# A change to a kernel

A Trainium2 kernel in Tile. Each change is traced through the code before it is run; then its result is given, and at the end why.

## The inputs

From the reference program:

~~~python
kernel_name = 'mk_gnn_resnorm_d1_gnn_160_9e9229'
def setup_inputs(seed: int = 0):
    np.random.seed(seed)
    _w = jnp.asarray
    def _rec_inputs():
        import jax
        import jax.numpy as jnp
        _gk = jax.random.key(seed)
        x = -1.686e-05 + 1 * jax.random.normal(jax.random.fold_in(_gk, 1), (50000, 160), jnp.float32)
        _s = jax.random.randint(jax.random.fold_in(_gk, 2), (800000,), 0, 50000, jnp.int32)
        _d = jax.random.randint(jax.random.fold_in(_gk, 3), (800000,), 0, 50000, jnp.int32)
        _loop = jnp.arange(50000, dtype=jnp.int32)
        src = jnp.concatenate([_s, _d, _loop])
        dst = jnp.concatenate([_d, _s, _loop])
        _o = jnp.argsort(dst, stable=True)
        src = src[_o]
        dst = dst[_o]
        edge_attr_4 = (-0.000107899 + 1.00008 * jax.random.normal(jax.random.fold_in(_gk, 11), (1650000, 4), jnp.float32))
        return x, src, dst, edge_attr_4
    x, src, dst, edge_attr_4 = _rec_inputs()
    def _L0_gnn_setup():
        import jax, jax.numpy as jnp
        import numpy as np
        N, E = (50000, 800000)
        MUL0, MUL1 = (64, 32)
        D = MUL0 + 3 * MUL1
        INV3 = float(1.0 / np.sqrt(3.0))
        INV6 = float(1.0 / np.sqrt(6.0))
        C0 = float(1.0 / np.sqrt(MUL0 + MUL1))
        C1 = float(np.sqrt(3.0 / (MUL0 + 2 * MUL1)))
        LIN_S = float(1.0 / np.sqrt(MUL0))
        LIN_V = float(1.0 / np.sqrt(MUL1))
        key = jax.random.key(seed)
        ks = jax.random.split(key, 10)
        x = jax.random.normal(ks[0], (N, D), dtype=jnp.float32)
        sh = jax.random.normal(ks[1], (E, 4), dtype=jnp.float32)
        edge_index = jax.random.randint(ks[2], (2, E), 0, N, dtype=jnp.int64)
        W1 = jax.random.normal(ks[3], (MUL0, MUL0), dtype=jnp.float32)
        W2 = jax.random.normal(ks[4], (MUL1, MUL0), dtype=jnp.float32)
        W3 = jax.random.normal(ks[5], (MUL0, MUL1), dtype=jnp.float32)
        W4 = jax.random.normal(ks[6], (MUL1, MUL1), dtype=jnp.float32)
        W5 = jax.random.normal(ks[7], (MUL1, MUL1), dtype=jnp.float32)
        Ws = jax.random.normal(ks[8], (MUL0, MUL0), dtype=jnp.float32)
        Wv = jax.random.normal(ks[9], (MUL1, MUL1), dtype=jnp.float32)
        return {'x': x, 'sh': sh, 'W1': W1, 'W2': W2, 'W3': W3, 'W4': W4, 'W5': W5, 'Ws': Ws, 'Wv': Wv, 'edge_index': edge_index}
    _L0_gnn_all = _L0_gnn_setup()
    _L0_gnn_in = {k: v for k, v in _L0_gnn_all.items() if k in ('W1', 'W2', 'W3', 'W4', 'W5', 'Ws', 'Wv', )}
    del _L0_gnn_all
    return {
        "x": x,
        "src": src,
        "dst": dst,
        "edge_attr_4": edge_attr_4,
        "L0_gnn_W1": _L0_gnn_in["W1"],
        "L0_gnn_W2": _L0_gnn_in["W2"],
        "L0_gnn_W3": _L0_gnn_in["W3"],
        "L0_gnn_W4": _L0_gnn_in["W4"],
        "L0_gnn_W5": _L0_gnn_in["W5"],
        "L0_gnn_Ws": _L0_gnn_in["Ws"],
        "L0_gnn_Wv": _L0_gnn_in["Wv"],
    }
~~~

## The kernel

This version passes the check below. Parts that the changes do not touch are left out, as marked.

~~~python
import math
from collections import deque
from contextlib import ExitStack
from functools import partial
import concourse.bass as bass
import concourse.tile as tile
from concourse import mybir
from concourse._compat import with_exitstack
from concourse.bass import ds
from concourse.masks import make_identity
F32 = mybir.dt.float32
I32 = mybir.dt.int32
BF16 = mybir.dt.bfloat16
U8 = mybir.dt.uint8
AF = mybir.ActivationFunctionType
ALU = mybir.AluOpType
AX = mybir.AxisListType
ET = mybir.EngineType
PSUM = bass.MemoryType.PSUM
LANDED = mybir.DependencyInfo(mybir.DependencyClass.Sync, mybir.DependencyReason.DATA)
P = 128
MUL0, MUL1 = 64, 32
D = MUL0 + 3 * MUL1
NK = 4
EPS = 1e-5
HALF = 0.5
# ... lines 27 to 30 left out
LIN_S = 1.0 / math.sqrt(MUL0)
LIN_V = 1.0 / math.sqrt(MUL1)
W = 32
QG = P // W
FB = P // NK
ND = D // FB
PG = 3
SG = 21
HEAD = 63
BP = 2
SB = 4
RP = 128
RS = 16
KM = 31
AHEAD = 3
SUMS = 3
# ... lines 47 to 50 left out
    nb = n_nodes // nblk
# ... lines 52 to 57 left out
    row = group * P + math.floor(per_unit * group * (1 - n_nodes / n_edges))
    assert row * n_nodes / n_edges + 5 * math.sqrt(row * n_nodes / n_edges / 16) < KM
    far = math.ceil(6 * math.sqrt(n_edges) / 2 * n_nodes / n_edges) + 2
    rows = math.ceil((n_edges - eh) / row) + 2
# ... lines 62 to 66 left out
def tile_gnn_resnorm(ctx: ExitStack, tc: tile.TileContext, x, src, dst, attr, W1, W2, W3, W4, W5, Ws, Wv, out, n_edges):
    nc = tc.nc
    N = x.shape[0]
    NBLK, NB, GA, G, NU, NG, L, NH, NR, FAR = plan(N, n_edges)
    EH = NH * G * P
    degree = n_edges / N
    const = ctx.enter_context(tc.tile_pool(name="const", bufs=1))
    dram = ctx.enter_context(tc.tile_pool(name="dram", bufs=1, space=bass.MemoryType.DRAM))
    ident = const.tile([P, P], F32, name="ident")
    make_identity(nc, ident)
    eps_t = const.tile([P, 1], F32, name="eps_t")
    nc.gpsimd.memset(eps_t, EPS * HALF * HALF)
    slots = const.tile([P, P], F32, name="slots")
    nc.gpsimd.iota(slots, pattern=[[1, P]], base=0, channel_multiplier=0, allow_small_or_imprecise_dtypes=True)
    BVd = dram.tile([D, NK * D], F32, name="BVd")
    BWk = const.tile([P, ND, D], F32, name="BWk")
    more = const.tile([1, 2], I32, name="more")
# ... lines 84 to 86 left out
    def weights(wp, psum):
        BS = wp.tile([MUL0, NK, D], F32, name="BS")
        BV = wp.tile([MUL1, 3, NK, D], F32, name="BV")
# ... lines 90 to 92 left out
        for name, w in (("W1", W1), ("W2", W2), ("W3", W3), ("W4", W4), ("W5", W5), ("Ws", Ws), ("Wv", Wv)):
            wsb[name] = wp.tile(list(w.shape), F32, name=name)
            nc.scalar.dma_start(wsb[name], w)
        def product(a, b):
            ra, ca = wsb[a].shape
            cb = wsb[b].shape[1]
            pt = psum.tile([ca, ra], F32, name="pt", tag="misc")
            nc.tensor.transpose(pt, wsb[a], ident[:ra, :ra])
            at = wp.tile([ca, ra], F32, name=f"{a}T")
            nc.vector.tensor_copy(at, pt)
            pp = psum.tile([ra, cb], F32, name="pp", tag="misc")
            nc.tensor.matmul(pp, at, wsb[b], start=True, stop=True)
            return pp
        def vec(rows, i):
            return rows[:, MUL0:D].rearrange("p (w i) -> p w i", i=3)[:, :, i]
        pp = product("W1", "Ws")
# ... lines 109 to 127 left out
    def norm1(pool, ph, xt, n):
        y = pool.tile([P, D], F32, name="y")
        nc.vector.scalar_tensor_tensor(y[:n], ph, 0.0, xt, op0=ALU.max, op1=ALU.add)
        st = pool.tile([P, 6], F32, name="st")
        nc.vector.bn_stats(st[:n], y[:n])
        mv = pool.tile([P, 2], F32, name="mv")
        nc.vector.bn_aggr(mv[:n], st[:n])
        return y, mv
    def norm2(pool, mv, n):
        rstd = pool.tile([P, 1], F32, name="rstd")
        nc.scalar.activation(rstd[:n], mv[:n, 1:2], AF.Sqrt, bias=eps_t[:n])
        return rstd
    def norm3(o, y, mv, rstd, n):
        nc.vector.reciprocal(rstd[:n], rstd[:n])
        nc.vector.tensor_scalar(o[:n], y[:n], mv[:n, 0:1], rstd[:n], op0=ALU.subtract, op1=ALU.mult)
        return o
    def near(g):
        p = g * G * P
        return p / degree if p <= EH else EH / degree + (p - EH) / (degree - 1)
    nblocks = math.ceil(N / P)
    S = SB * P
# ... lines 149 to 154 left out
    NSC = math.ceil(NG / SG)
# ... lines 156 to 161 left out
    NSEG = seg_of[-1] + 1
    assert seg_of == sorted(seg_of) and set(seg_of) == set(range(NSEG)) and NSEG * S >= nblocks * P
    TW = max(h - k * S for h, k in zip(high, seg_of)) + W
    first_of = [seg_of.index(k) for k in range(NSEG)]
    last_of = [max(g for g in range(NG) if low[g] < (b + 1) * P) for b in range(nblocks)]
    with tc.tile_pool(name="once", bufs=1) as once, tc.tile_pool(name="raw", bufs=2) as rawp, \
            tc.tile_pool(name="idx", bufs=2) as idxp, tc.tile_pool(name="rows", bufs=4) as rowp, \
            tc.tile_pool(name="hots", bufs=1) as hotp, tc.tile_pool(name="ops", bufs=AHEAD + 1) as op, tc.tile_pool(name="sums", bufs=2) as sump, \
            tc.tile_pool(name="ring", bufs=2) as ringp, tc.tile_pool(name="node", bufs=6) as np_, \
            tc.tile_pool(name="ahead", bufs=6) as aheadp, \
            tc.tile_pool(name="psC", bufs=1, space=PSUM) as psC, tc.tile_pool(name="psK", bufs=1, space=PSUM) as psK, \
            tc.tile_pool(name="psP", bufs=1, space=PSUM) as psP, tc.tile_pool(name="psA", bufs=SUMS, space=PSUM) as psA, \
            tc.tile_pool(name="psM", bufs=1, space=PSUM) as psM, ExitStack() as later_pools:
        spotp, ownp = (later_pools.enter_context(tc.tile_pool(name=name, bufs=bufs))
                       for name, bufs in (("spot", 3), ("own", 2)))
        extremes = once.tile([P, 2, NSC], F32, name="extremes")
        count_ = once.tile([1, SG], F32, name="count")
        nc.gpsimd.iota(count_, pattern=[[1, SG]], base=0, channel_multiplier=0, allow_small_or_imprecise_dtypes=True)
        dev = once.tile([1, SG], F32, name="dev")
        nc.vector.memset(dev, 0.0)
        bank = psC.tile([P, 4, P], F32, name="bank")
        slotsP = bank[:, 0, :]
        nc.vector.tensor_copy(slotsP, slots)
        shareP, sumP = bank[:, 3, 64:64 + NK], bank[:, 3, 96:96 + BP * P // W]
        dq = nc.sync
        begun = []
        def load(s):
            g0 = s * SG
            ng = min(NG, g0 + SG) - g0
            u0, f0 = (g0 * G, g0) if s + 1 < NSC else ((g0 + ng) * G - P, g0 + ng - W)
            at = (g0 * G - u0, g0 - f0, ng)
            def fetch(to, what, c):
                rows = what.rearrange("(u i q) -> i u q", u=P, i=NK)
                dq.dma_start(to, rows)
            def fetch_first(to, what, c):
                firsts = what.rearrange("(g q) -> g q", g=W)[:, 0:1]
                with nc.allow_non_contiguous_dma(reason="one number of each group"):
                    dq.dma_start(to, firsts.unsqueeze(0).to_broadcast([NK, W, 1]))
            if g0 >= NH:
                C = 2 + NK
                if s * SG > NH:
                    f0 = g0 + ng - W
                    at = (at[0], g0 - f0, ng)
                p0, q0 = u0 * P - EH, f0 * G * P - EH
                r6 = rawp.tile([P, NK * W * C], F32, name="raw").rearrange("p (b e c) -> p b e c", b=NK, e=W)
                fd = rawp.tile([P, 1], F32, name="fd")
                fetch_first(fd, edges[0, q0 * C + 1:(q0 + W * G * P) * C + 1], C)
                fetch(r6.rearrange("p b e c -> p b (e c)"), edges[0, p0 * C:(p0 + P * P) * C], C)
                return s, at, None, None, fd, r6[:, :, :, 0:2].rearrange("p b e c -> p c b e"), r6[:, :, :, 2:]
            e, f = slice(u0 * P, (u0 + P) * P), slice(f0 * G * P, (f0 + W) * G * P)
            raw = rawp.tile([P, NK * W * (2 + NK)], F32, name="raw")
            ri = raw.bitcast(I32)[:, :2 * NK * W].rearrange("p (c b e) -> p c b e", c=2, b=NK)
            ra = raw[:, 2 * NK * W:].rearrange("p (b e k) -> p b e k", b=NK, e=W)
            fi = rawp.tile([P, 1], I32, name="fi")
            fetch(ri[:, 0], src1[e].rearrange("e o -> (e o)"), 1)
            fetch(ri[:, 1], dst1[e].rearrange("e o -> (e o)"), 1)
            fetch_first(fi, dst1[f].rearrange("e o -> (e o)"), 1)
            fetch(ra.rearrange("p b e k -> p b (e k)"), attr[e].rearrange("e k -> (e k)"), NK)
            return s, at, ri, fi, None, None, ra
        def cast(loaded):
            s, at, ri, fi, fd, ef, af = loaded
            if ri is not None:
                ef = rawp.tile([P, 2, NK, W], F32, name="rf")
                fd = rawp.tile([P, 1], F32, name="ff")
                if s == 0:
                    nc.vector.tensor_copy(ef[:, 0], ri[:, 0])
                nc.scalar.copy(fd, fi)
                begun.append(nc.scalar.copy(ef[:, 1:], ri[:, 1:]) if s == 0 else nc.scalar.copy(ef, ri))
            return s, at, fd, ef, af
        sources = [once.tile([P, P], I32, name=f"sources{i}") for i in range(2)]
        def clip_sources(s, n, us):
            si = sources[s % 2]
            begun.append(nc.vector.tensor_scalar(si[:, :n], bank[:, 1, us], 0.0, float(N - 1), op0=ALU.max, op1=ALU.min))
            tc.declare_no_dep(begun[-1].ins, group=f"gathered{s % 2}", reason="VectorE has turned the sums of their rows")
            return si
        def turned(a, b):
            return bank[:, 1 + a:1 + b, :].rearrange("p c (l b) -> p c b l", b=NK)
        spot_of, spots_of, ring = {}, {}, {}
        def aim(s, ng, baseB):
# ... lines 241 to 243 left out
            center = idxp.tile([1, SG], I32, name="center")
            nc.vector.tensor_scalar(center, count_, each, near(g0) + (gs.start - g0) * each, op0=ALU.mult, op1=ALU.add)
            to = idxp.tile([1, SG], F32, name="to")
            nc.vector.scalar_tensor_tensor(to[:, :ng], center[:, :ng], float(-off), baseB[0:1, :ng], op0=ALU.add, op1=ALU.max)
            nc.vector.scalar_tensor_tensor(to[:, :ng], center[:, :ng], float(off), to[:, :ng], op0=ALU.add, op1=ALU.min)
            off_ = idxp.tile([1, SG], F32, name="off_")
            nc.vector.tensor_tensor(off_[:, :ng], baseB[0:1, :ng], to[:, :ng], op=ALU.not_equal)
            nc.vector.tensor_tensor(dev[:, :ng], dev[:, :ng], off_[:, :ng], op=ALU.add)
            spot = spotp.tile([1, SG], I32, name="spot")
# ... lines 253 to 257 left out
        def find(g):
            if g not in spot_of:
                s, u = g // SG, g % SG
                n = min(math.ceil(SG / 2), SG - u, NG - g)
                _, v = nc.values_load_multi_w_load_instructions(
                    spots_of[s][0:1, u:u + n], engines=[ET.DVE], min_val=0, max_val=TW - W,
                    skip_runtime_bounds_check_because="held within bounds")
                for i in range(n):
                    k = seg_of[g + i]
                    spot_of[g + i] = nc.s_assert_within(v[i], low[g + i] - k * S, high[g + i] - k * S,
                                                        skip_runtime_bounds_check_because="held within bounds")
            return spot_of.pop(g)
        def place(cast_):
# ... lines 271 to 277 left out
            baseB = idxp.tile([P, W], F32, name="baseB")
# ... lines 279 to 286 left out
            pk = psK.tile([P, NK, P], F32, name="pk")
# ... lines 288 to 291 left out
            rel = idxp.tile([P, P], F32, name="rel")
# ... lines 293 to 299 left out
        def gather(s, placed, u, n):
            xg = rowp.tile([P, PG * G, D], F32, name="xg")
            for j in range(n):
                tc.add_to_no_dep_group(f"gathered{s % 2}", nc.gpsimd.indirect_dma_start(
                    out=xg[:, j, :], out_offset=None, in_=x,
                    in_offset=bass.IndirectOffsetOnAxis(ap=placed[0][:, u + j:u + j + 1], axis=0)).ins)
            return [xg[:, j, :] for j in range(n)]
        def spread(placed, u, n):
            si, rel, pk = placed
            hot = hotp.tile([P, PG * G, W], F32, name="hot")
            nc.vector.tensor_tensor(hot[:, :n], slotsP[:, 0:W].unsqueeze(1).to_broadcast([P, n, W]),
                                    rel[:, u:u + n].unsqueeze(2).to_broadcast([P, n, W]), op=ALU.is_equal)
            ha = op.tile([P, PG * G, NK, W], F32, name="ha")
            nc.vector.tensor_tensor(ha[:, :n], hot[:, :n].unsqueeze(2).to_broadcast([P, n, NK, W]),
                                    pk[:, :, u:u + n].rearrange("p k u -> p u k").unsqueeze(3)
                                    .to_broadcast([P, n, NK, W]), op=ALU.mult)
            return ha
        written = {"misc": [], "ps": []}
        def fresh(kind):
            written[kind].append([])
        def wrote(kind, ins):
            ws = written[kind]
            for old in ws[-1 - SUMS] if kind == "ps" and len(ws) > SUMS else []:
                tc.declare_no_dep(ins.ins, old, reason="its reader has waited for it")
            ws[-1].append(ins.ins)
            return ins
        def group_sums(p, rows, ha):
            ps = psA.tile([P, PG, D], F32, name="ps")
            fresh("ps")
            for j, xr in enumerate(rows):
                mm = nc.tensor.matmul(ps[:, j // G, :], ha[:, j].rearrange("p k w -> p (k w)"), xr,
                                      start=j % G == 0, stop=j % G == G - 1)
                if j % G == 0:
                    wrote("ps", mm)
                else:
                    written["ps"][-1].append(mm.ins)
                yield ps
        def turn_sums(p, ps):
            s, g, ng = pairs[p]
            at = sump.tile([P, PG, ND, W], F32, name="sums")
# ... lines 340 to 350 left out
        C = 2 + NK
        npacks = math.ceil(NR / RP)
        real = math.ceil((n_edges - EH) / L)
        LW = math.ceil(L / W) * W
        def row_start(r):
            lo, hi = (math.floor(r * L * (1 - 1 / degree)) - 2 * FAR - 2, math.ceil(r * L * (1 - 1 / degree)) + 2 * FAR + 2)
            return (max(lo, 0), hi if r else 0), (max(math.floor((EH + r * L) / degree) - FAR - 2, 0),
                                                  math.ceil((EH + r * L) / degree) + FAR + 2)
        edges = dram.tile([1, (row_start(NR - 1)[0][1] + L) * C], F32, name="edges")
        selves = dram.tile([1, (row_start(NR - 1)[1][1] + W) * NK], F32, name="selves")
# ... lines 361 to 363 left out
        def row_table(tmp):
            raw = tmp.tile([npacks, RP + 1], I32, name="raw")
            at = tmp.tile([npacks, RP + 1], F32, name="at")
            node = tmp.tile([npacks, RP + 1], F32, name="node")
            whole = tmp.tile([npacks, RP + 1], I32, name="whole")
# ... lines 369 to 377 left out
            zeros = tmp.tile([P, nz * NK], F32, name="zeros")
# ... lines 379 to 401 left out
        def pack(c):
# ... lines 403 to 407 left out
            def read():
                T["pri"] = pri = packp.tile([P, 2, L + 1], I32, name="pri")
                T["pra"] = pra = packp.tile([P, LW, NK], F32, name="pra")
                dq.dma_start(pri[:n, 0, :L], src1[e].rearrange("(r e) o -> r (e o)", e=L))
                dq.dma_start(pri[:n, 1, :L], dst1[e].rearrange("(r e) o -> r (e o)", e=L))
                dq.dma_start(pri[:n, 1, L:], dst1[e0 + L:e0 + L + n * L].rearrange("(r e) o -> r (e o)", e=L)[:, 0:1])
                dq.dma_start(pra[:n, :L].rearrange("r e k -> r (e k)"), attr[e].rearrange("(r e) k -> r (e k)", e=L))
            def begin():
                T["prow"] = rows = packp.tile([P, L + 1, C], F32, name="prow")
# ... lines 417 to 419 left out
                T["marks"] = psP.tile([P, 1024], F32, name="marks")
                T["cum"] = packp.tile([P, L + 1], F32, name="cum")
                T["hit"] = packp.tile([P, L], F32, name="hit")
                T["mine"] = packp.tile([P, W, NK], F32, name="mine")
# ... lines 424 to 428 left out
            def count(h, a, e):
                rows, m, cum, hit = T["prow"], T["marks"][:n], T["cum"], T["hit"][:, a:e]
                q = slice(0, e - a)
                nc.scalar.copy(m[:, q], T["pri"][:n, 0, a:e])
                nc.vector.tensor_tensor(hit[:n, q], m[:, q], rows[:n, a:e, 1], op=ALU.is_equal)
                nc.vector.tensor_tensor(m[:, q], m[:, q], rows[:n, a + 1:e + 1, 1], op=ALU.not_equal)
                nc.vector.tensor_tensor(m[:, q], m[:, q], hit[:n, q], op=ALU.mult)
                nc.vector.tensor_tensor_scan(cum[:n, a + 1:e + 1], m[:, q], limit[:n].to_broadcast([n, e - a]),
                                             cum[:n, a:a + 1], op0=ALU.add, op1=ALU.min)
            def mark(h, a, e):
                rows, m, cum, far = T["prow"], T["marks"][:n], T["cum"], T["far"]
                q = slice(0, e - a)
                nc.vector.scalar_tensor_tensor(m[:, q], cum[:n, a:e], float(KM), m[:, q], op0=ALU.is_lt, op1=ALU.mult)
                nc.vector.scalar_tensor_tensor(far[:n, a:e], m[:, q], 0.0, cum[:n, a + 1:e + 1],
                                               op0=ALU.is_equal, op1=ALU.mult)
                nc.vector.tensor_tensor(m[:, q], m[:, q], cum[:n, a + 1:e + 1], op=ALU.mult)
            def examine(h, a, e):
                rows, m, wk = T["prow"], T["marks"][:n], T["hit"][:, a:e]
                q = slice(0, e - a)
                col = slice(c, c + 1)
                nc.vector.scalar_tensor_tensor(wk[:n, q], rows[:n, a:e, 1], rows[:n, 0, 1:2], m[:, q],
                                               op0=ALU.subtract, op1=ALU.subtract)
                nc.vector.scalar_tensor_tensor(wk[:n, q], wk[:n, q], 1.0, m[:, q], op0=ALU.add, op1=ALU.mult)
                nc.vector.tensor_reduce(packed[:n, 0, col], wk[:n, q], axis=AX.X, op=ALU.min)
                nc.vector.tensor_reduce(packed[:n, 1, col], wk[:n, q], axis=AX.X, op=ALU.max)
            def aim(h, a, e):
                m, to = T["marks"][:n], T["hit"].bitcast(I32)[:n, a:e]
                q = slice(0, e - a)
                nc.vector.tensor_tensor(to, place_[:n, a:e], m[:, q], op=ALU.subtract)
                nc.vector.tensor_scalar(to, to, W - 1, W, op0=ALU.bitwise_and, op1=ALU.bitwise_or)
                nc.vector.scalar_tensor_tensor(to, m[:, q], 0.0, to, op0=ALU.is_gt, op1=ALU.mult)
            for h, (a, e_) in enumerate(halves):
                steps += [partial(f, h, a, e_) for f in (count, mark, examine, aim)]
            def close():
                rows, cum = T["prow"], T["cum"]
                nc.vector.scalar_tensor_tensor(counts[:n, 0, c:c + 1], cum[:n, L:L + 1], rows[:n, 0, 1:2], rows[:n, L, 1:2],
                                               op0=ALU.add, op1=ALU.subtract)
                f = max(0, min(n, real - 1 - r0))
                if f:
                    nc.vector.tensor_copy(counts[:f, 1, c:c + 1], cum[:f, L:L + 1])
            steps.append(close)
            def shift(b, far, what, last):
                d = 1 << b
                less, m = T["less"], T["marks"]
                mi = m[:n].bitcast(I32)
                for a, e in halves:
# ... lines 475 to 486 left out
                    yield
            def moves(far, what, all_):
                bits = KM.bit_length()
                for b in range(bits):
                    yield from shift(b, T[far].bitcast(I32), T[what], b == bits - 1 and not all_)
            def pick(a, e):
                m = T["marks"][:n, 0:e - a]
                nc.vector.tensor_scalar(m, T["hit"].bitcast(I32)[:n, a:e], float(W), None, op0=ALU.is_equal)
                pra = T["pra"][:n, a:e]
                nc.vector.tensor_tensor(pra, pra, m.unsqueeze(2).to_broadcast([n, e - a, NK]), op=ALU.mult)
            def collect():
                nc.vector.tensor_reduce(T["mine"][:n], T["pra"][:n].rearrange("p (m w) k -> p w k m", w=W),
                                        axis=AX.X, op=ALU.add)
# ... lines 500 to 506 left out
            def store(head, j):
# ... lines 508 to 516 left out
                for i in range(m):
# ... lines 518 to 522 left out
                    if r0 + p < real:
                        v = nc.s_assert_within(spot[ni + i], nlo * 4 * NK, nhi * 4 * NK,
                                               skip_runtime_bounds_check_because="held within bounds")
                        put(self_bytes, v, T["mine"][p:p + 1, :W // 2 if head else W, :])
            def put(mem, at, what):
                size = 4 * what.shape[1] * what.shape[2]
                dq.dma_start(mem[ds(at, size)].rearrange("(o f) -> o f", o=1),
                             what.bitcast(U8).rearrange("p e c -> p (e c)"))
            def stored():
                rows_stored[0] = r0 + n
            for head, j in [(False, j) for j in range(RS)] + [(True, 0)]:
                steps.append(partial(store, head, j))
            return steps + [stored]
        def rows_of(b):
            nb = min(P, N - b * P)
            return nb, slice(b * P, b * P + nb)
        def together(b):
            bs = list(range(b // BP * BP, min(nblocks, b // BP * BP + BP)))
            return bs if all(rows_of(i)[0] == P for i in bs) else [b]
        def ahead(bs):
            nb = rows_of(bs[0])[0]
            n0, n1 = rows_of(bs[0])[1].start, rows_of(bs[-1])[1].stop
            xt = aheadp.tile([P, BP, D], F32, name="xt")
            dq.dma_start(xt[:nb, :len(bs)], x[n0:n1, :].rearrange("(h n) d -> n h d", h=len(bs)))
            mv = np_.tile([P, BP, 2], F32, name="mv")
            return [(xt, mv, h) for h in range(len(bs))]
        def begin_segment(k):
            ring[k] = ringp.tile([P, ND, TW], F32, name="ring")
            own = own_blocks(k)
            end = min((own[-1][-1] + 1) * P, nblocks * P) - k * S if own else 0
            (nc.vector if k else nc.gpsimd).memset(ring[k][:, :, end:], 0.0)
        def own_blocks(k):
            if min((k + 1) * S, N) <= row_start(0)[1][0]:
                return []
            return [list(range(b, min(b + BP, nblocks))) for b in range(k * SB, min((k + 1) * SB, nblocks), BP)]
        def ask_own(k, bs, got):
            n0, n1 = rows_of(bs[0])[1].start, rows_of(bs[-1])[1].stop
            assert rows_stored[0] == NR or row_start(rows_stored[0])[1][0] >= n1
            n = n1 - n0
            nq = next(q for q in range(math.ceil(n / W), n + 1) if n % q == 0)
            m = n // nq
            assert nq <= BP * P // W
            xr = ownp.tile([P, BP * P // W, D], F32, name="xr")
            sa = ownp.tile([P, BP * P // W, NK], F32, name="sa")
            got.extend((xr, sa, nq))
            mine = x[n0:n1, :].rearrange("(w q) d -> w (q d)", q=nq)
            shares = selves[0, n0 * NK:n1 * NK].rearrange("(w f) -> w f", w=m)
            if m == W:
                dq.dma_start(xr[:, :nq].rearrange("p q d -> p (q d)"), mine.unsqueeze(0).to_broadcast([NK, W, nq * D]))
                dq.dma_start(sa[:, :nq].rearrange("p q k -> p (q k)"),
                             shares.unsqueeze(0).to_broadcast([NK, W, nq * NK]))
                return
            nc.vector.memset(xr[:, :nq], 0.0)
            nc.vector.memset(sa[:, :nq], 0.0)
            for part in range(NK):
                r = slice(part * W, part * W + m)
                dq.dma_start(xr[r, :nq].rearrange("p q d -> p (q d)"), mine)
                dq.dma_start(sa[r, :nq].rearrange("p q k -> p (q k)"), shares)
        def set_own(k, bs, got):
            xr, sa, nq = got
            nc.vector.tensor_tensor(sa[:, :nq], sa[:, :nq], shareP.unsqueeze(1).to_broadcast([P, nq, NK]), op=ALU.mult)
            nc.vector.tensor_reduce(sumP[:, :nq], sa[:, :nq], axis=AX.X, op=ALU.add)
            nc.vector.tensor_tensor(xr[:, :nq], xr[:, :nq], sumP[:, :nq].unsqueeze(2).to_broadcast([P, nq, D]), op=ALU.mult)
            c0 = bs[0] * P - k * S
            c1 = (bs[-1] + 1) * P - k * S
            assert c0 + nq * W <= TW
            nc.vector.transpose(ring[k][:, :, c0:c0 + nq * W].rearrange("p b (w q) -> p q b w", q=nq),
                                xr[:, :nq].rearrange("p q (b f) -> p q b f", f=FB))
            if c0 + nq * W < c1:
                nc.vector.memset(ring[k][:, :, c0 + nq * W:c1], 0.0)
        products = {}
        def block(b, xt, mv, h):
            nb, row = rows_of(b)
            k, c0 = b // SB, b % SB * P
            bs = together(b)
            if b == bs[0]:
                products[b] = psM.tile([P, BP, D], F32, name="phb", tag="misc")
                fresh("misc")
            ph = products[bs[0]]
            for i in range(ND):
                wrote("misc", nc.tensor.matmul(ph[:nb, h], ring[k][:, i, c0:c0 + nb], BWk[:, i, :],
                                               start=i == 0, stop=i == ND - 1))
                yield 1
            if b != bs[-1]:
                return
            n = len(bs)
            y = xt[:nb, :n]
            nc.vector.scalar_tensor_tensor(y, ph[:nb, :n], 0.0, y, op0=ALU.max, op1=ALU.add)
            st = np_.tile([P, BP, 6], F32, name="st")
            for i in range(n):
                nc.vector.bn_stats(st[:nb, i], y[:, i])
            for i in range(n):
                nc.vector.bn_aggr(mv[:nb, i], st[:nb, i])
        pairs = [(s, g, min(PG, NG - g, (s + 1) * SG - g)) for s in range(NSC)
                 for g in range(s * SG, min(NG, (s + 1) * SG), PG)]
        ones = once.tile([P, P], F32, name="ones")
        nc.vector.memset(ones, 1.0)
# ... lines 620 to 625 left out
        for _ in placing:
            pass
        first_ones = [begun[0].ins, begun[1].ins, begun[-2].ins, begun[-1].ins]
        strayed = once.tile([P, 2], F32, name="strayed")
        nc.vector.memset(strayed, 0.0)
        spots = once.tile([npacks, 2 * RP], I32, name="spots")
        limit = once.tile([P, 1], F32, name="limit")
        nc.vector.memset(limit, float(KM))
        quarter = once.tile([P, NK], F32, name="quarter")
        of_k = once.tile([P, NK], F32, name="of_k")
        nc.gpsimd.iota(quarter, pattern=[[-W, NK]], base=0, channel_multiplier=1, allow_small_or_imprecise_dtypes=True)
        nc.vector.tensor_scalar(of_k, quarter, 0.0, None, op0=ALU.is_ge)
        nc.vector.scalar_tensor_tensor(shareP, quarter, float(W), of_k, op0=ALU.is_lt, op1=ALU.mult)
        none = once.tile([P, 1], I32, name="none")
        nc.vector.memset(none, 0)
        packed = once.tile([P, 2, npacks], F32, name="packed")
        counts = once.tile([P, 2, npacks], F32, name="counts")
# ... lines 643 to 645 left out
        place_ = once.tile([P, L], F32, name="place")
        nc.gpsimd.iota(place_, pattern=[[1, L]], base=1, channel_multiplier=0, allow_small_or_imprecise_dtypes=True)
        later = {}
        tasks, credit = deque(), [0.0]
        def after_pair(p, f, *args):
            later.setdefault(p, []).append((f, args))
        def hand_over(p):
            for f, args in later.pop(p, []):
                tasks.append((f, args))
        def work(more_):
            credit[0] = min(credit[0] + more_, more_)
            while tasks and credit[0] > 0:
                if isinstance(tasks[0], tuple):
                    f, args = tasks[0]
                    tasks[0] = f(*args) or iter(())
                cost = next(tasks[0], None)
                if cost is None:
                    tasks.popleft()
                else:
                    credit[0] -= cost
        of_nodes, rstds = {}, {}
        def do_ahead(b):
            bs = together(b)
            if b == bs[0]:
                of_nodes.update(zip(bs, ahead(bs)))
        def do_block(b):
            yield from block(b, *of_nodes[b])
        def do_root(b):
            bs = together(b)
            if b == bs[-1]:
                n, (_, mv, _) = rows_of(b)[0], of_nodes[b]
                rstds[b] = np_.tile([P, BP], F32, name="rstd")
                nc.scalar.activation(rstds[b][:n, :len(bs)], mv[:n, :len(bs), 1], AF.Sqrt, bias=eps_t[:n])
        def do_store(b):
            bs = together(b)
            if b == bs[-1]:
                n, rstd = rows_of(b)[0], rstds.pop(b)
                nc.vector.reciprocal(rstd[:n, :len(bs)], rstd[:n, :len(bs)])
                for i in bs:
                    xt, mv, h = of_nodes[i]
                    nc.vector.tensor_scalar(xt[:n, h], xt[:n, h], mv[:n, h, 0:1], rstd[:n, h:h + 1],
                                            op0=ALU.subtract, op1=ALU.mult)
        def do_send(b):
            bs = together(b)
            if b == bs[-1]:
                n0, n1 = rows_of(bs[0])[1].start, rows_of(b)[1].stop
                xt = of_nodes[b][0]
                dq.dma_start(out[n0:n1, :].rearrange("(h n) d -> n h d", h=len(bs)), xt[:rows_of(b)[0], :len(bs)])
                for i in bs:
                    of_nodes.pop(i)
        def do_cast(s):
            raws[s] = cast(raws[s])
        def do_place(s):
            yield from place(raws.pop(s))
        def flag(i, most):
            return nc.values_load(more[0:1, i:i + 1], min_val=0, max_val=most,
                                  skip_runtime_bounds_check_because="0 or the number of passes")
        def examine_all():
            checks = ((extremes[:, 0], ALU.min, 0.0, ALU.is_lt), (extremes[:, 1], ALU.max, W - 1.0, ALU.is_gt),
# ... lines 705 to 709 left out
            worst = once.tile([P, len(checks)], F32, name="worst")
            wrong = once.tile([P, len(checks)], F32, name="wrong")
# ... lines 712 to 716 left out
            bad = once.tile([P, 1], F32, name="bad")
# ... lines 718 to 722 left out
        def read_flags():
            flags.extend((flag(0, 1), flag(1, NB)))
        START = 2
        raws, has, flags = {}, {}, []
        def spread_pair(p):
            if p < len(pairs):
                s, g, ng = pairs[p]
                has[p] = spread(placed[s], (g - s * SG) * G, ng * G)
        for p in range(AHEAD):
            spread_pair(p)
        per = SG // PG
        def reach(s):
            end = min(NG, (s + 1) * SG) * G * P
            if s * SG < NH:
                return 0
            if s + 1 < NSC:
                end = max(end, (s * SG * G + P) * P)
            if s * SG == NH:
                end = max(end, (s * SG + W) * G * P)
            return end - EH
# ... lines 743 to 751 left out
        for k in range(1, NSEG):
            p = first_of[k] // PG
            after_pair(max(p - 2, START), begin_segment, k)
            for bs in own_blocks(k):
                got = []
                after_pair(p - 5, ask_own, k, bs, got)
                after_pair(p - 2, set_own, k, bs, got)
        for b, g in enumerate(last_of):
            p = g // PG
            after_pair(max(p - 2, START - 1), do_ahead, b)
            for d, f in ((1, do_block), (2, do_root), (3, do_store), (4, do_send)):
                after_pair(p + d, f, b)
        later_pools.enter_context(tc.manual_schedule(engines={ET.SP, ET.PE, ET.DVE, ET.Activation}))
        turning = None
        for p, (s, g, ng) in enumerate(pairs):
            if p % per == 0 and s + 1 < NSC:
                end = reach(s + 1)
                assert end <= 0 or rows_stored[0] == NR or end <= row_start(rows_stored[0])[0][0]
                raws[s + 1] = load(s + 1)
                after_pair(p + 1, do_cast, s + 1)
                if s + 2 == NSC:
                    after_pair(p + 4, examine_all)
                    after_pair(p + 6, read_flags)
            rows = gather(s, placed[s], (g - s * SG) * G, ng * G)
            for j, ps in enumerate(group_sums(p, rows, has.pop(p))):
                if j == 1 and turning:
                    turn_sums(*turning)
                    turning = None
                if j == 3:
                    spread_pair(p + AHEAD)
                    if (p + AHEAD) % per == per - 1 and s + 1 < NSC:
                        for _ in do_place(s + 1):
                            pass
# ... lines 785 to 796 left out
            if p == START - 2:
                with ExitStack() as behind, tc.tile_pool(name="begin", bufs=1) as beginp:
# ... lines 799 to 801 left out
            if p == START - 1:
                with ExitStack() as behind, tc.tile_pool(name="table", bufs=1) as tablep:
# ... lines 804 to 806 left out
                packp = later_pools.enter_context(tc.tile_pool(name="pack", bufs=1))
# ... lines 808 to 813 left out
    JU = NU // P
    mm_d = dram.tile([2, NU], F32, name="mm_d")
    tab_d = dram.tile([2, NB], I32, name="tab_d")
    tab = const.tile([1, 2, NB], I32, name="tab")
    CB = math.ceil(NB / P)
    while NB % CB:
        CB += 1
    PB = NB // CB
    SEG = JU * max(s for s in range(1, 17) if P % s == 0)
    once_more, blocks = flags
    general = ctx.enter_context(tc.tile_pool(name="general", bufs=1))
    base = general.tile([P, NB], F32, name="base")
    BWh = general.tile([D // 2, 2, NK, D], F32, name="BWh")
    with tc.tile_pool(name="up", bufs=1) as up, tc.tile_pool(name="us", bufs=2) as us, tc.For_i(0, once_more, 1):
        nc.scalar.dma_start(BWh.rearrange("p h k o -> p h (k o)"), BVd.rearrange("(h p) o -> p h o", h=2))
        nc.gpsimd.iota(base, pattern=[[NBLK, NB]], base=0, channel_multiplier=0, allow_small_or_imprecise_dtypes=True)
        dall = up.tile([P, JU, P], I32, name="dall")
        mm = up.tile([P, 2, JU], F32, name="mm")
# ... lines 832 to 835 left out
        lob = up.tile([PB, CB], F32, name="lob")
        hib = up.tile([PB, CB], F32, name="hib")
# ... lines 838 to 842 left out
        far = up.tile([PB, 2, CB, nseg], F32, name="far2")
        for s in range(nseg):
            seg = us.tile([PB, 2, SEG], F32, name="seg")
            nc.sync.dma_start(seg, mm_d[:, s * SEG:(s + 1) * SEG].unsqueeze(0).to_broadcast([PB, 2, SEG]))
            num = us.tile([PB, 2, SEG], F32, name="num")
# ... lines 848 to 851 left out
            for c in range(CB):
                hit = us.tile([PB, SEG], F32, name="hit")
                nc.vector.tensor_scalar(hit, seg[:, 1], lob[:, c:c + 1], None, op0=ALU.is_ge)
                nc.vector.scalar_tensor_tensor(hit, seg[:, 0], hib[:, c:c + 1], hit, op0=ALU.is_lt, op1=ALU.mult)
                at = us.tile([PB, 2, SEG], F32, name="at")
                nc.vector.tensor_mul(at, num, hit.unsqueeze(1).to_broadcast([PB, 2, SEG]))
                nc.vector.tensor_reduce(far[:, :, c, s], at, axis=AX.X, op=ALU.max)
        ends = up.tile([PB, 2, CB], F32, name="ends")
        nc.vector.tensor_reduce(ends, far, axis=AX.X, op=ALU.max)
        f = up.tile([PB, CB], F32, name="f")
        nc.vector.tensor_scalar(f, ends[:, 0], -1.0, float(NU), op0=ALU.mult, op1=ALU.add)
        nc.vector.tensor_tensor(f, f, ends[:, 1], op=ALU.min)
        ti = up.tile([PB, 2, CB], I32, name="ti")
# ... lines 865 to 867 left out
        nc.sync.dma_start(tab, tab_d.unsqueeze(0))
    def table(row, b):
        return nc.values_load(tab[0:1, row, ds(b, 1)], engines=mybir.ALL_ENGINES, min_val=0, max_val=NU - GA + 1,
                              skip_runtime_bounds_check_because="computed here, as a number of units")
    with tc.tile_pool(name="edges2", bufs=2) as ep, tc.tile_pool(name="ops2", bufs=2) as op, \
            tc.tile_pool(name="node2", bufs=1) as np_, tc.tile_pool(name="psA2", bufs=2, space=PSUM) as psA, \
            tc.tile_pool(name="psF2", bufs=1, space=PSUM) as psF:
        with tc.For_i(0, blocks, 1) as b:
            u0 = table(0, b)
            u1 = table(1, b)
            acc = np_.tile([NBLK, NK, D], F32, name="acc")
            nc.vector.memset(acc, 0.0)
            with tc.For_i(u0, u1, GA) as u:
                u = nc.s_assert_within(u, 0, NU - GA, skip_runtime_bounds_check_because="below u1")
                s_t = ep.tile([P, GA], I32, name="s_t")
                d_t = ep.tile([P, GA], I32, name="d_t")
                a_t = ep.tile([P, GA, NK], F32, name="a_t")
# ... lines 885 to 888 left out
                rel = ep.tile([P, GA], F32, name="rel2")
                nc.vector.tensor_scalar(rel, d_t, base[:, ds(b, 1)], None, op0=ALU.subtract)
                xg = op.tile([P, GA, D], F32, name="xg2")
# ... lines 892 to 895 left out
                hot = op.tile([P, GA, NBLK], F32, name="hotb")
                nc.vector.tensor_tensor(hot, slots[:, :NBLK].unsqueeze(1).to_broadcast([P, GA, NBLK]),
                                        rel.unsqueeze(2).to_broadcast([P, GA, NBLK]), op=ALU.is_equal)
                xa = op.tile([P, GA, NK, D], F32, name="xa")
                nc.vector.tensor_mul(xa, xg.unsqueeze(2).to_broadcast([P, GA, NK, D]),
                                     a_t.unsqueeze(3).to_broadcast([P, GA, NK, D]))
                ps = psA.tile([NBLK, 2, 512], F32, name="ps2")
# ... lines 903 to 909 left out
            for h in range(2):
                pt = psF.tile([D // 2, NK, P], F32, name="pt2")
                for k in range(NK):
                    nc.tensor.transpose(pt[:, k, :NBLK], acc[:, k, h * (D // 2):(h + 1) * (D // 2)], ident[:NBLK, :NBLK])
                at = np_.tile([D // 2, NK, NBLK], F32, name=f"ac{h}")
                nc.scalar.copy(at, pt[:, :, :NBLK])
                parts.append(at)
            ph = psF.tile([NBLK, D], F32, name="ph2")
# ... lines 918 to 923 left out
            xt = np_.tile([NBLK, D], F32, name="xt2")
            nc.scalar.dma_start(xt, x[row, :])
            y, mv = norm1(np_, ph, xt, NBLK)
            o = np_.tile([P, D], F32, name="o")
            norm3(o, y, mv, norm2(np_, mv, NBLK), NBLK)
            nc.scalar.dma_start(out[row, :], o[:NBLK])
_WEIGHTS = ["L0_gnn_W1", "L0_gnn_W2", "L0_gnn_W3", "L0_gnn_W4", "L0_gnn_W5", "L0_gnn_Ws", "L0_gnn_Wv"]
def kernel(**inputs):
# ... lines 932 to 947 left out
    args = [nc.dram_tensor(name, a.shape, mybir.dt.from_np(a.dtype), kind="ExternalInput").ap()
            for name, a in arrays.items()]
    out = nc.dram_tensor("out_0", x.shape, F32, kind="ExternalOutput").ap()
# ... lines 951 to 955 left out
~~~

## The check

Each version is built for the chip and then run in the instruction-level simulator with its race detector on. The run must end, and the outputs must be finite and agree with the reference within bounds. A version can fail by a data race, a semaphore race, a deadlock, NaN or inf, wrong values, a read of memory that it has not written, or a refusal by the build. The simulator fills memory that was never written with NaN and refuses most reads of bytes that still belong to an earlier tile. Tile gives a tile its slot at its first write; tiles of one tag take their slots in the order in which the code first writes them, while other ready work may be reordered; a deadlock over slots is found when the kernel is built.

## Change 1, to the kernel above

~~~diff
--- before.py
+++ after.py
@@ -37,7 +37,9 @@
 PG = 3
 SG = 21
 HEAD = 63
-BP = 2
+BP = 4
+AT = 2
+REST = 8
 SB = 4
 RP = 128
 RS = 16
@@ -168,12 +170,12 @@
             tc.tile_pool(name="idx", bufs=2) as idxp, tc.tile_pool(name="rows", bufs=4) as rowp, \
             tc.tile_pool(name="hots", bufs=1) as hotp, tc.tile_pool(name="ops", bufs=AHEAD + 1) as op, tc.tile_pool(name="sums", bufs=2) as sump, \
             tc.tile_pool(name="ring", bufs=2) as ringp, tc.tile_pool(name="node", bufs=6) as np_, \
-            tc.tile_pool(name="ahead", bufs=6) as aheadp, \
+            tc.tile_pool(name="ahead", bufs=3) as aheadp, \
             tc.tile_pool(name="psC", bufs=1, space=PSUM) as psC, tc.tile_pool(name="psK", bufs=1, space=PSUM) as psK, \
             tc.tile_pool(name="psP", bufs=1, space=PSUM) as psP, tc.tile_pool(name="psA", bufs=SUMS, space=PSUM) as psA, \
             tc.tile_pool(name="psM", bufs=1, space=PSUM) as psM, ExitStack() as later_pools:
         spotp, ownp = (later_pools.enter_context(tc.tile_pool(name=name, bufs=bufs))
-                       for name, bufs in (("spot", 3), ("own", 2)))
+                       for name, bufs in (("spot", 3), ("own", 1)))
         extremes = once.tile([P, 2, NSC], F32, name="extremes")
         count_ = once.tile([1, SG], F32, name="count")
         nc.gpsimd.iota(count_, pattern=[[1, SG]], base=0, channel_multiplier=0, allow_small_or_imprecise_dtypes=True)
@@ -182,7 +184,7 @@
         bank = psC.tile([P, 4, P], F32, name="bank")
         slotsP = bank[:, 0, :]
         nc.vector.tensor_copy(slotsP, slots)
-        shareP, sumP = bank[:, 3, 64:64 + NK], bank[:, 3, 96:96 + BP * P // W]
+        shareP, sumP = bank[:, 3, 64:64 + NK], bank[:, 3, 96:96 + SB * P // W]
         dq = nc.sync
         begun = []
         def load(s):
@@ -191,8 +193,8 @@
             u0, f0 = (g0 * G, g0) if s + 1 < NSC else ((g0 + ng) * G - P, g0 + ng - W)
             at = (g0 * G - u0, g0 - f0, ng)
             def fetch(to, what, c):
-                rows = what.rearrange("(u i q) -> i u q", u=P, i=NK)
-                dq.dma_start(to, rows)
+                rows = what.rearrange("(j i q) -> i j q", j=P // AT, i=NK)
+                dq.dma_start(to.rearrange("p (j t) q -> p j (t q)", t=AT), rows)
             def fetch_first(to, what, c):
                 firsts = what.rearrange("(g q) -> g q", g=W)[:, 0:1]
                 with nc.allow_non_contiguous_dma(reason="one number of each group"):
@@ -538,14 +540,14 @@
             return nb, slice(b * P, b * P + nb)
         def together(b):
             bs = list(range(b // BP * BP, min(nblocks, b // BP * BP + BP)))
-            return bs if all(rows_of(i)[0] == P for i in bs) else [b]
+            return [i for i in bs if (rows_of(i)[0] == P) == (rows_of(b)[0] == P)]
         def ahead(bs):
             nb = rows_of(bs[0])[0]
             n0, n1 = rows_of(bs[0])[1].start, rows_of(bs[-1])[1].stop
             xt = aheadp.tile([P, BP, D], F32, name="xt")
-            dq.dma_start(xt[:nb, :len(bs)], x[n0:n1, :].rearrange("(h n) d -> n h d", h=len(bs)))
+            dq.dma_start(xt[:nb, :len(bs)], x[n0:n1, :].rearrange("(n h) d -> n h d", h=len(bs)))
             mv = np_.tile([P, BP, 2], F32, name="mv")
-            return [(xt, mv, h) for h in range(len(bs))]
+            return xt, mv
         def begin_segment(k):
             ring[k] = ringp.tile([P, ND, TW], F32, name="ring")
             own = own_blocks(k)
@@ -554,16 +556,16 @@
         def own_blocks(k):
             if min((k + 1) * S, N) <= row_start(0)[1][0]:
                 return []
-            return [list(range(b, min(b + BP, nblocks))) for b in range(k * SB, min((k + 1) * SB, nblocks), BP)]
+            return [list(range(k * SB, min((k + 1) * SB, nblocks)))]
         def ask_own(k, bs, got):
             n0, n1 = rows_of(bs[0])[1].start, rows_of(bs[-1])[1].stop
             assert rows_stored[0] == NR or row_start(rows_stored[0])[1][0] >= n1
             n = n1 - n0
             nq = next(q for q in range(math.ceil(n / W), n + 1) if n % q == 0)
             m = n // nq
-            assert nq <= BP * P // W
-            xr = ownp.tile([P, BP * P // W, D], F32, name="xr")
-            sa = ownp.tile([P, BP * P // W, NK], F32, name="sa")
+            assert nq <= SB * P // W
+            xr = ownp.tile([P, SB * P // W, D], F32, name="xr")
+            sa = ownp.tile([P, SB * P // W, NK], F32, name="sa")
             got.extend((xr, sa, nq))
             mine = x[n0:n1, :].rearrange("(w q) d -> w (q d)", q=nq)
             shares = selves[0, n0 * NK:n1 * NK].rearrange("(w f) -> w f", w=m)
@@ -590,29 +592,28 @@
                                 xr[:, :nq].rearrange("p q (b f) -> p q b f", f=FB))
             if c0 + nq * W < c1:
                 nc.vector.memset(ring[k][:, :, c0 + nq * W:c1], 0.0)
-        products = {}
-        def block(b, xt, mv, h):
-            nb, row = rows_of(b)
-            k, c0 = b // SB, b % SB * P
-            bs = together(b)
-            if b == bs[0]:
-                products[b] = psM.tile([P, BP, D], F32, name="phb", tag="misc")
+        def block(bs, xt, mv):
+            nb = rows_of(bs[0])[0]
+            n, k, c0 = len(bs), bs[0] // SB, bs[0] % SB * P
+            assert n == 1 or c0 + n * nb <= S
+            st = np_.tile([P, BP, 6], F32, name="st")
+            for h0 in range(0, n, AT):
+                hs = range(h0, min(n, h0 + AT))
+                ph = psM.tile([P, AT, D], F32, name="phb", tag="misc")
                 fresh("misc")
-            ph = products[bs[0]]
-            for i in range(ND):
-                wrote("misc", nc.tensor.matmul(ph[:nb, h], ring[k][:, i, c0:c0 + nb], BWk[:, i, :],
-                                               start=i == 0, stop=i == ND - 1))
-                yield 1
-            if b != bs[-1]:
-                return
-            n = len(bs)
-            y = xt[:nb, :n]
-            nc.vector.scalar_tensor_tensor(y, ph[:nb, :n], 0.0, y, op0=ALU.max, op1=ALU.add)
-            st = np_.tile([P, BP, 6], F32, name="st")
-            for i in range(n):
-                nc.vector.bn_stats(st[:nb, i], y[:, i])
-            for i in range(n):
-                nc.vector.bn_aggr(mv[:nb, i], st[:nb, i])
+                for h in hs:
+                    for i in range(ND):
+                        nodes = ring[k][:, i, c0:c0 + n * nb].rearrange("p (c h) -> p h c", h=n)[:, h]
+                        wrote("misc", nc.tensor.matmul(ph[:nb, h - h0], nodes, BWk[:, i, :], start=i == 0, stop=i == ND - 1))
+                        yield 1
+                y = xt[:nb, hs.start:hs.stop]
+                nc.vector.scalar_tensor_tensor(y, ph[:nb, :len(hs)], 0.0, y, op0=ALU.max, op1=ALU.add)
+                for h in hs:
+                    nc.vector.bn_stats(st[:nb, h], xt[:nb, h])
+                for h in hs:
+                    nc.vector.bn_aggr(mv[:nb, h], st[:nb, h])
+                for _ in range(REST if hs.stop < n else 0):
+                    yield 1
         pairs = [(s, g, min(PG, NG - g, (s + 1) * SG - g)) for s in range(NSC)
                  for g in range(s * SG, min(NG, (s + 1) * SG), PG)]
         ones = once.tile([P, P], F32, name="ones")
@@ -664,35 +665,24 @@
                 else:
                     credit[0] -= cost
         of_nodes, rstds = {}, {}
-        def do_ahead(b):
-            bs = together(b)
-            if b == bs[0]:
-                of_nodes.update(zip(bs, ahead(bs)))
-        def do_block(b):
-            yield from block(b, *of_nodes[b])
-        def do_root(b):
-            bs = together(b)
-            if b == bs[-1]:
-                n, (_, mv, _) = rows_of(b)[0], of_nodes[b]
-                rstds[b] = np_.tile([P, BP], F32, name="rstd")
-                nc.scalar.activation(rstds[b][:n, :len(bs)], mv[:n, :len(bs), 1], AF.Sqrt, bias=eps_t[:n])
-        def do_store(b):
-            bs = together(b)
-            if b == bs[-1]:
-                n, rstd = rows_of(b)[0], rstds.pop(b)
-                nc.vector.reciprocal(rstd[:n, :len(bs)], rstd[:n, :len(bs)])
-                for i in bs:
-                    xt, mv, h = of_nodes[i]
-                    nc.vector.tensor_scalar(xt[:n, h], xt[:n, h], mv[:n, h, 0:1], rstd[:n, h:h + 1],
-                                            op0=ALU.subtract, op1=ALU.mult)
-        def do_send(b):
-            bs = together(b)
-            if b == bs[-1]:
-                n0, n1 = rows_of(bs[0])[1].start, rows_of(b)[1].stop
-                xt = of_nodes[b][0]
-                dq.dma_start(out[n0:n1, :].rearrange("(h n) d -> n h d", h=len(bs)), xt[:rows_of(b)[0], :len(bs)])
-                for i in bs:
-                    of_nodes.pop(i)
+        def do_ahead(bs):
+            of_nodes[bs[0]] = ahead(bs)
+        def do_block(bs):
+            yield from block(bs, *of_nodes[bs[0]])
+        def do_root(bs):
+            n, (_, mv) = rows_of(bs[0])[0], of_nodes[bs[0]]
+            rstds[bs[0]] = np_.tile([P, BP], F32, name="rstd")
+            nc.scalar.activation(rstds[bs[0]][:n, :len(bs)], mv[:n, :len(bs), 1], AF.Sqrt, bias=eps_t[:n])
+        def do_store(bs):
+            n, rstd, (xt, mv) = rows_of(bs[0])[0], rstds.pop(bs[0]), of_nodes[bs[0]]
+            nc.vector.reciprocal(rstd[:n, :len(bs)], rstd[:n, :len(bs)])
+            for h in range(len(bs)):
+                nc.vector.tensor_scalar(xt[:n, h], xt[:n, h], mv[:n, h, 0:1], rstd[:n, h:h + 1],
+                                        op0=ALU.subtract, op1=ALU.mult)
+        def do_send(bs):
+            n0, n1 = rows_of(bs[0])[1].start, rows_of(bs[-1])[1].stop
+            xt, _ = of_nodes.pop(bs[0])
+            dq.dma_start(out[n0:n1, :].rearrange("(n h) d -> n h d", h=len(bs)), xt[:rows_of(bs[0])[0], :len(bs)])
         def do_cast(s):
             raws[s] = cast(raws[s])
         def do_place(s):
@@ -757,10 +747,11 @@
                 after_pair(p - 5, ask_own, k, bs, got)
                 after_pair(p - 2, set_own, k, bs, got)
         for b, g in enumerate(last_of):
-            p = g // PG
-            after_pair(max(p - 2, START - 1), do_ahead, b)
-            for d, f in ((1, do_block), (2, do_root), (3, do_store), (4, do_send)):
-                after_pair(p + d, f, b)
+            bs, p = together(b), g // PG
+            if b == bs[-1]:
+                after_pair(max(p - 2, START - 1), do_ahead, bs)
+                for d, f in ((1, do_block), (3, do_root), (4, do_store), (5, do_send)):
+                    after_pair(p + d, f, bs)
         later_pools.enter_context(tc.manual_schedule(engines={ET.SP, ET.PE, ET.DVE, ET.Activation}))
         turning = None
         for p, (s, g, ng) in enumerate(pairs):
@@ -768,10 +759,11 @@
                 end = reach(s + 1)
                 assert end <= 0 or rows_stored[0] == NR or end <= row_start(rows_stored[0])[0][0]
                 raws[s + 1] = load(s + 1)
-                after_pair(p + 1, do_cast, s + 1)
                 if s + 2 == NSC:
                     after_pair(p + 4, examine_all)
                     after_pair(p + 6, read_flags)
+            if p % per == 2 and s + 1 < NSC:
+                do_cast(s + 1)
             rows = gather(s, placed[s], (g - s * SG) * G, ng * G)
             for j, ps in enumerate(group_sums(p, rows, has.pop(p))):
                 if j == 1 and turning:
~~~

### Trace

1. The diff, hunk by hunk.
- Constants: `BP` 2→4, new `AT = 2`, `REST = 8`.
- Pools: `ahead` bufs 6→3, `own` bufs 2→1.
- `sumP` becomes `bank[:, 3, 96:112]` (was 96:104).
- `fetch`: 64 pairs of units per transfer instead of 128 units, for indices, attributes and packed edges.
- `together`, `ahead`: four blocks per tile `xt`; node order within `xt` becomes `(n h)`.
- `own_blocks`, `ask_own`, `set_own`: one list per segment; `xr` is [128,16,160], `sa` is [128,16,4].
- `block`: two passes of two blocks, each with its own `phb` PSUM tile; strided stationary operand; idle yields.
- `do_*` take a list; root, store and send move to p+3, p+4, p+5.
- `do_cast` leaves the task queue and runs at `p % per == 2`.

2. `fetch`. Does the new layout still give every edge to its group? Old: partition i*32+w, column b holds unit u=4w+b, edges i*32+e. New: source [4,64,64·C], destination [128,2,64·C]. Partition i*32+w, slot j, is pair 2w+j; column 2j+t holds edges i*64+t*32+e of that pair. Units 2j' and 2j'+1 exchange edges, and no edge leaves its 256-edge pair. Indices and attributes use the same function, so the fields of one edge stay together.

3. Do pairs stay inside a group? That needs an even `G`, which `plan` sets in lines left out. A load has 128 units, so 21·G ≤ 128 and G ≤ 6; the choice of SG=21 fits G=6 (126 units), and 768/33+5·sqrt(23.3/16) is about 29, under `KM`. With G=6, g0·G and (g0+ng)·G−128 are even, so pair boundaries agree with group boundaries. The inference is strong, but G is not printed. `fetch_first` still reads each group's first number separately, so the base is unaffected. Sums over a group do not depend on edge order.

4. Are the merged views legal? `ri[:, 0]` has b stride 32 and e stride 1; the packed view has b stride 192 and (e c) contiguous; both fold `(t q)` as one run. The byte range is the same as before, so `reach` still bounds it.

5. `together`. N=50000 gives 391 blocks, the last with 80 rows. b=0: [0,1,2,3]. b=200: [200..203]. b=388: [388,389], because 390 is not full; b=390: [390]. Since `SB` is 4, no list crosses a segment. `if b == bs[-1]` schedules each list once.

6. Node order. `ahead` puts node n0+c·n+h at partition c, slot h. `block` takes `"p (c h) -> p h c"` of columns c0..c0+n·nb, so stationary column c is node n0+c·n+h. `do_send` writes by `"(n h) d -> n h d"`. All three agree: for n=4, c=127, h=3, each gives offset 511. For 390, n=1, c0=256, 80 columns. The assertion sees 512 ≤ 512 for a full list. The step of four fp32 lies in the free dimension, while partitions step one row, as the Trainium skill's SBUF page requires.

7. PSUM in `block`. `phb` stays [128,2,160], 1280 bytes, one bank. h=0 runs five matmuls to `stop`, then h=1 starts; the PSUM page says `first_mm` clears bits and not data, so h=0's finished sums survive. The second pass makes a new `phb` in the only slot. Could that deadlock? Its first matmul follows the code for the first pass's `scalar_tensor_tensor`, the sole reader; PE waits for DVE, and that DVE instruction waits only for the first pass's matmuls. There is no cycle. `wrote("misc", ...)` removes no dependency because `kind == "ps"` fails.

8. Statistics. Pass 0 writes `st` and `mv` slots 0,1 and pass 1 slots 2,3; for [388,389] there is one pass, and for [390] `hs` is one slot. `do_root` reads `mv[:n, :len(bs), 1]`, all written. Tasks run first in, first out, so root cannot be traced before its block generator ends. Reads stay within rows nb and the list length.

9. Slots of `xt`. Asked at p−2 and sent at p+5, so about seven pairs, against 512/23.3/3≈7.3 pairs per segment: two lists normally, three at the end with [390]. Three slots hold them, and a fourth allocation follows the send of the oldest. The bytes are equal: 6·1280 and 3·2560.

10. Slots of `own`. `ask_own` for k runs at p−5 and `set_own` at p−2; the next segment's ask comes about two pairs after this segment begins. The set precedes it in the queue, so one slot suffices. Bytes: `xr` 2·5120 before, 10240 now. Node tiles grow by at most 72·6=432 bytes, a small sum.

11. Own rows. Full segment: n=512, nq=16, m=32, assertion 16≤16. Last: n=336; 11 does not divide it, 12 does, so m=28. Four 28-row transfers follow memsets, and `(w q)` gives column w·12+q, with w≥28 zero. The transpose fills 384 columns, and `c1` is 391·128−97·512=384. `begin_segment` clears from 384. No hole remains. The rows-stored assertion already met n1 of the segment's second half at the same p−5.

12. `sumP` now uses columns 104..111 of bank row 3. Does any other user own them? The printed names include `slotsP` row 0, `shareP` 64..67 and `turned` rows from 1; `place` is partly left out, so the page shows no conflict.

13. Ring lifetime. `begin_segment(k)` is queued about two pairs before segment k; block reads for k−2 are queued near the start of k−1, about five pairs earlier. Queue order keeps those reads first. Since `last_of` of the final block of a list governs, all four blocks have their sums, with the same offset p+1 as before.

14. `do_cast`. Load at p%7==0, cast at 2, and `do_place` at 3 when j==3 (3+3=6=per−1). Raws are cast before being placed. ScalarE waits for DMAs issued two pairs earlier; those do not wait for the cast.

15. The send moves to p+5, past the last pair. Whether the left-out drain of `later` reaches it is not shown; a fixed count there would leave output unwritten. The added REST yields likewise depend on unseen credit.

16. Weighing: no printed line gives a fault. The riskiest new access is the strided `nodes` read paired with the new row order, closed by the matching `"(n h) d -> n h d"` in load and send. The residue is G's parity and the unseen drain. Forecast: it passes.

Verdict before the run: it passes the check (chance of passing: 77 in 100).

### Result

The version passed the check. It also gave the right result on a Trainium2 chip.

## Why change 1 passed

A near version deadlocked:

~~~text
DeadlockException: Deadlock detected!
Tile xt_85308 (needed by I-85309, InstDMACopy from kernel.py::548) is waiting for a slot of tag 'xt' (without tag= or offset=, a tile's tag is its name) of pool 'ahead' (bufs=3); all of that tag's slots are held by xt_84840, xt_85058, xt_85291.
If the tiles on a line above must be live at the same time, raise bufs= for their tag or give some of them another tag.
  line 943, in kernel: with tile.TileContext(nc) as tc:
~~~

From that version to this one:

~~~diff
--- before.py
+++ after.py
@@ -541,5 +541,5 @@
         def together(b):
             bs = list(range(b // BP * BP, min(nblocks, b // BP * BP + BP)))
-            return bs if all(rows_of(i)[0] == P for i in bs) else [b]
+            return [i for i in bs if (rows_of(i)[0] == P) == (rows_of(b)[0] == P)]
         def ahead(bs):
             nb = rows_of(bs[0])[0]
~~~

The tightest place is the end of the node blocks, where the `ahead` pool has gone from `bufs=6` to `bufs=3`. An `xt` is first written in `ahead`, by a load on `dq = nc.sync`, queued from `p - 2`; its last use is the store in `do_send`, queued from `p + 5` on the same queue. SP is under `manual_schedule`, so a load placed ahead of the store that frees its slot cannot let that store go first.

With the new `together`, the last lists are [384..387], [388, 389] and [390]: three tiles for three slots.

The near version's `else [b]` splits the partial group into [388], [389] and [390]. These three, with [384..387], want four slots. The message fits this: `xt_85308` waits while three other `xt` tiles hold all the slots. It is likely block 390's load, with the holders being [384..387], [388] and [389]; the message gives no block numbers. Taking the trace's pace of about 23.3 nodes per group, the last load comes some three pairs after block 387's pair, before that list's store at five. Only the `return` line in `together` differs. The slot limit comes from the code and the message. The build stopped, so no program of the near version reached a chip.

The trace in hindsight. The forecast was right. Step 9, with the lists of step 5, decided it: "three at the end with [390]" is exactly what the near version breaks.

Step 11 is false in "Four 28-row transfers": the loop `for part in range(NK)` issues two per part, one into `xr` and one into `sa`, so eight.

Step 7 is too strong in "waits only for the first pass's matmuls": that `scalar_tensor_tensor` also reads `y`, a part of `xt`, so it waits for the load in `ahead` too. That load is queued pairs earlier and does not wait for this list's matmuls, so there is still no cycle.

Step 3 rested on an unprinted `G`, and its 768 leaves out the second term of `row`; steps 9 and 13 take their pace from that `G`, and past `EH` `near` divides by `degree - 1`, which makes it about 24 nodes per group. Steps 12 and 15 met left-out lines in `place` and in the drain of `later`. The pass settles, for these inputs, that the regrouping and the drain give the right result; the chip run agrees. It does not print `G`.

To carry over. When blocks are batched and the pool's `bufs` is cut, list the batches at the ragged end and count the tiles loaded before the oldest one's store on the same manually scheduled queue; a fallback to single blocks can need one slot more than the pool has.
